# A change to a kernel

A Trainium2 kernel in Tile. Each change is traced through the code before it is run; then its result is given, and at the end why.

## The reference

~~~python
import numpy as np
import jax
import jax.numpy as jnp
def _softmax(x, axis=-1):
    return jax.nn.softmax(x, axis=axis)
def _gelu(x):
    return jax.nn.gelu(x, approximate=True)
def _silu(x):
    return jax.nn.silu(x)
def _sigmoid(x):
    return jax.nn.sigmoid(x)
def _layernorm(x, axis=-1, eps=1e-5):
    m = jnp.mean(x, axis=axis, keepdims=True)
    v = jnp.var(x, axis=axis, keepdims=True)
    return (x - m) / jnp.sqrt(v + eps)
def _scatter_add(tgt, idx, src, axis=0):
    return tgt.at[idx].add(src)
def _segment_sum(src, seg, n):
    return jax.ops.segment_sum(src, seg, n)
kernel_name = 'mk_conv_preact_d1_conv_nchw512_2eafdf'
def setup_inputs(seed: int = 0):
    np.random.seed(seed)
    _w = jnp.asarray
    def _rec_inputs():
        import jax
        import jax.numpy as jnp
        _gk = jax.random.key(seed)
        x = -0.0002928 + 1 * jax.random.normal(jax.random.fold_in(_gk, 1), (8, 512, 32, 32), jnp.float32)
        return x
    x = _rec_inputs()
    def _L0_conv_setup():
        import jax, jax.numpy as jnp
        import numpy as np
        B, C1, C2, N, F, HEADS, E = (8, 512, 512, 2, 32, 4, 0.5)
        C = int(C2 * E)
        HD = C // HEADS
        BN_EPS = 0.001
        def conv2d(x, w, pad):
            return jax.lax.conv_general_dilated(x, w, (1, 1), [(pad, pad), (pad, pad)], dimension_numbers=('NCHW', 'OIHW', 'NCHW'))
        def bn_eval(x, p):
            g, b, m, v = p
            s = (g / jnp.sqrt(v + BN_EPS))[:, None, None]
            return (x - m[:, None, None]) * s + b[:, None, None]
        def cbs(x, w, p, pad):
            return jax.nn.silu(bn_eval(conv2d(x, w, pad), p))
        def bot_attention(x, qkv_w, rw, rh):
            b, c, h, w = x.shape
            hw = h * w
            qkv = conv2d(x, qkv_w, 0).reshape(b, 3, HEADS, HD, hw)
            q, k, v = (qkv[:, 0], qkv[:, 1], qkv[:, 2])
            r = (rw + rh).reshape(1, HEADS, HD, hw)
            logits = jnp.einsum('bhdi,bhdj->bhij', q, k + r) * HD ** (-0.5)
            a = jax.nn.softmax(logits, axis=-1)
            out = jnp.einsum('bhij,bhdj->bhdi', a, v)
            return out.reshape(b, c, h, w)
        key = jax.random.key(seed)
        ks = iter(jax.random.split(key, 32))
        def nrm(shape, s=0.05):
            return jax.random.normal(next(ks), shape, jnp.float32) * s
        def bnp(cc):
            return jnp.stack([1.0 + 0.1 * jax.random.normal(next(ks), (cc,), jnp.float32), 0.1 * jax.random.normal(next(ks), (cc,), jnp.float32), 0.1 * jax.random.normal(next(ks), (cc,), jnp.float32), 0.5 + jax.random.uniform(next(ks), (cc,), jnp.float32)])
        return {'x': jax.random.normal(next(ks), (B, C1, F, F), jnp.float32), 'cv1_w': nrm((2 * C, C1, 1, 1)), 'cv1_bn': bnp(2 * C), 'cv2_w': nrm((C2, (2 + N) * C, 1, 1)), 'cv2_bn': bnp(C2), 'm_cv1_w': nrm((N, C, C, 3, 3)), 'm_cv1_bn': jnp.stack([bnp(C) for _ in range(N)]), 'm_qkv_w': nrm((N, 3 * C, C, 1, 1)), 'm_rw': jax.random.normal(next(ks), (N, 1, HEADS, HD, 1, F), jnp.float32), 'm_rh': jax.random.normal(next(ks), (N, 1, HEADS, HD, F, 1), jnp.float32), 'm_cv2_w': nrm((N, C, C, 1, 1)), 'm_cv2_bn': jnp.stack([bnp(C) for _ in range(N)])}
    _L0_conv_all = _L0_conv_setup()
    _L0_conv_in = {k: v for k, v in _L0_conv_all.items() if k in ('cv1_w', 'cv1_bn', 'cv2_w', 'cv2_bn', 'm_cv1_w', 'm_cv1_bn', 'm_qkv_w', 'm_rw', 'm_rh', 'm_cv2_w', 'm_cv2_bn', )}
    del _L0_conv_all
    return {
        "x": x,
        "L0_conv_cv1_w": _L0_conv_in["cv1_w"],
        "L0_conv_cv1_bn": _L0_conv_in["cv1_bn"],
        "L0_conv_cv2_w": _L0_conv_in["cv2_w"],
        "L0_conv_cv2_bn": _L0_conv_in["cv2_bn"],
        "L0_conv_m_cv1_w": _L0_conv_in["m_cv1_w"],
        "L0_conv_m_cv1_bn": _L0_conv_in["m_cv1_bn"],
        "L0_conv_m_qkv_w": _L0_conv_in["m_qkv_w"],
        "L0_conv_m_rw": _L0_conv_in["m_rw"],
        "L0_conv_m_rh": _L0_conv_in["m_rh"],
        "L0_conv_m_cv2_w": _L0_conv_in["m_cv2_w"],
        "L0_conv_m_cv2_bn": _L0_conv_in["m_cv2_bn"],
    }
def reference(x, L0_conv_cv1_w, L0_conv_cv1_bn, L0_conv_cv2_w, L0_conv_cv2_bn, L0_conv_m_cv1_w, L0_conv_m_cv1_bn, L0_conv_m_qkv_w, L0_conv_m_rw, L0_conv_m_rh, L0_conv_m_cv2_w, L0_conv_m_cv2_bn):
    import jax
    import jax.numpy as jnp
    def _L0_conv_ref(x, cv1_w, cv1_bn, cv2_w, cv2_bn, m_cv1_w, m_cv1_bn, m_qkv_w, m_rw, m_rh, m_cv2_w, m_cv2_bn):
        import jax, jax.numpy as jnp
        import numpy as np
        B, C1, C2, N, F, HEADS, E = (8, 512, 512, 2, 32, 4, 0.5)
        C = int(C2 * E)
        HD = C // HEADS
        BN_EPS = 0.001
        def conv2d(x, w, pad):
            return jax.lax.conv_general_dilated(x, w, (1, 1), [(pad, pad), (pad, pad)], dimension_numbers=('NCHW', 'OIHW', 'NCHW'))
        def bn_eval(x, p):
            g, b, m, v = p
            s = (g / jnp.sqrt(v + BN_EPS))[:, None, None]
            return (x - m[:, None, None]) * s + b[:, None, None]
        def cbs(x, w, p, pad):
            return jax.nn.silu(bn_eval(conv2d(x, w, pad), p))
        def bot_attention(x, qkv_w, rw, rh):
            b, c, h, w = x.shape
            hw = h * w
            qkv = conv2d(x, qkv_w, 0).reshape(b, 3, HEADS, HD, hw)
            q, k, v = (qkv[:, 0], qkv[:, 1], qkv[:, 2])
            r = (rw + rh).reshape(1, HEADS, HD, hw)
            logits = jnp.einsum('bhdi,bhdj->bhij', q, k + r) * HD ** (-0.5)
            a = jax.nn.softmax(logits, axis=-1)
            out = jnp.einsum('bhij,bhdj->bhdi', a, v)
            return out.reshape(b, c, h, w)
        t = cbs(x, cv1_w, cv1_bn, 0)
        ys = [t[:, :C], t[:, C:]]
        for i in range(N):
            yi = ys[-1]
            z = cbs(yi, m_cv1_w[i], m_cv1_bn[i], 1)
            z = bot_attention(z, m_qkv_w[i], m_rw[i], m_rh[i])
            z = jax.nn.silu(bn_eval(conv2d(z, m_cv2_w[i], 0), m_cv2_bn[i]))
            ys.append(yi + z)
        return cbs(jnp.concatenate(ys, axis=1), cv2_w, cv2_bn, 0)
    def _gn(v, G=32, eps=1e-5):
        B_, C_, H_, W_ = v.shape
        g = v.reshape(B_, G, C_ // G, H_, W_)
        m = jnp.mean(g, axis=(2, 3, 4), keepdims=True)
        s = jnp.var(g, axis=(2, 3, 4), keepdims=True)
        return ((g - m) / jnp.sqrt(s + eps)).reshape(v.shape)
    def _ln_c(v, eps=1e-6):
        m = jnp.mean(v, axis=1, keepdims=True)
        s = jnp.var(v, axis=1, keepdims=True)
        return (v - m) / jnp.sqrt(s + eps)
    def _ln_t(v, eps=1e-5):
        m = jnp.mean(v, axis=-1, keepdims=True)
        s = jnp.var(v, axis=-1, keepdims=True)
        return (v - m) / jnp.sqrt(s + eps)
    def _to_tokens(v):
        B_, C_, H_, W_ = v.shape
        return v.reshape(B_, C_, H_ * W_).transpose(0, 2, 1)
    def _from_tokens(t, like):
        B_, C_, H_, W_ = like.shape
        return t.transpose(0, 2, 1).reshape(B_, C_, H_, W_)
    x = x + _L0_conv_ref(_gn(x), L0_conv_cv1_w, L0_conv_cv1_bn, L0_conv_cv2_w, L0_conv_cv2_bn, L0_conv_m_cv1_w, L0_conv_m_cv1_bn, L0_conv_m_qkv_w, L0_conv_m_rw, L0_conv_m_rh, L0_conv_m_cv2_w, L0_conv_m_cv2_bn)
    return x
~~~

## The kernel

This version passes the check below. Parts that the changes do not touch are left out, as marked.

~~~python
from contextlib import ExitStack, nullcontext
from types import SimpleNamespace
import concourse.bass as bass
import concourse.tile as tile
from concourse import mybir
from concourse._compat import with_exitstack
from concourse.bass import ts
from concourse.masks import make_identity
F32 = mybir.dt.float32
I32 = mybir.dt.int32
AF = mybir.ActivationFunctionType
ALU = mybir.AluOpType
# ... lines 13 to 19 left out
HD = 64
# ... lines 21 to 38 left out
):
# ... lines 40 to 42 left out
    N, C = m_cv1_w.shape[:2]
    F = m_rw.shape[2]
    NX = C1 // P
# ... lines 46 to 49 left out
    NH = HW // HALF
    ROWS = HALF // F
    SCALE = HD**-0.5
    NT = F // 4
    TILES = NT * NT
    G = 2
    NP = B // G
    NI = 3
    CPS = ((0, 5), (1, 2), (3, 4))
    RING = 10
    NG = NM * NH
    KB, CO = (2 + N) * NM // 2, C2 // 2
    assert B % G == 0 and NP >= 2 and N == 2
    const = ctx.enter_context(tc.tile_pool(name="const", bufs=1))
# ... lines 64 to 66 left out
    def load_x(pool, b, c, bufs):
        xt = pool.tile([P, HW], F32, tag="x", name="x", bufs=bufs)
        src = x[b, ts(c, P), :] if isinstance(b, int) else x[bass.ds(b, 1), ts(c, P), :][0]
        nc.sync.dma_start(xt, src)
        return xt
# ... lines 72 to 79 left out
    Y1, Y2 = ypad[:G], ypad[G:]
# ... lines 81 to 92 left out
    xs = [load_x(act, 0, c, NX) for c in range(NX // 2)]
# ... lines 94 to 102 left out
    NBN = 2 * NM + 2 * N * NM + NO
# ... lines 104 to 107 left out
        at = bn_at
# ... lines 109 to 113 left out
    bn_m2 = [bn_slot(m_cv2_bn[n], NM) for n in range(N)]
# ... lines 115 to 158 left out
    def make_sq(n, tiles, sums):
        blocks = [[t.rearrange("p (w c o) -> p c w o", w=3, c=NM)[:, o] for t in tiles] for o in range(NM)]
        last = sums_of(blocks, sums)
# ... lines 162 to 206 left out
    def loader(key):
        kind = key[0]
        if kind == "u":
            _, n, oc, i, cp = key
            w = ring([P, NM, 2, 2, P], "u")
            nc.sync.dma_start(w, u_dram[n][oc][i][cp])
        elif kind == "sq":
            _, n, _, j = key
# ... lines 215 to 230 left out
    def feed(keys):
        for key in keys:
            if key not in fed:
                fed[key] = loader(key)
# ... lines 235 to 237 left out
    def units(n):
        return [("u", n, oc, i, cp) for oc in range(NM) for i in range(NI) for cp in (1, 2, 0)]
# ... lines 240 to 243 left out
        for j, (at, size) in enumerate(SQ):
# ... lines 245 to 265 left out
    sh = const.tile([P, NBN], F32, name="sh")
    bh = const.tile([P, NBN], F32, name="bh")
    rstd = const.tile([P, NBN], F32, name="rstd")
    u_dram = [
        [
            [[tc.dram_tile([P, NM, 2, 2, P], F32, name=f"u{n}{oc}{i}{cp}") for cp in range(3)] for i in range(NI)]
# ... lines 272 to 275 left out
    v_dram = [[tc.dram_tile([P, 2, 2 * P], F32, name=f"v{i}{cp}") for cp in range(3)] for i in range(NI)]
# ... lines 277 to 279 left out
    def make_u(n, oc, k, area, full=None):
# ... lines 281 to 283 left out
        for i in (2, 0, 1):
            if i == 0:
                tt(mid[:, 1], g0, g2, ALU.add)
                tt(mid[:, 0], mid[:, 1], g1, ALU.add)
                last = tt(mid[:, 1], mid[:, 1], g1, ALU.subtract)
            elif i == 1:
                stt(mid[:, 1], g2, 4.0, g0, ALU.mult, ALU.add)
                stt(mid[:, 0], g1, 2.0, mid[:, 1], ALU.mult, ALU.add)
                last = stt(mid[:, 1], g1, -2.0, mid[:, 1], ALU.mult, ALU.add)
            rows = raw[:, 0::2] if i == 2 else mid
            c0, c1, c2 = (rows[:, :, c] for c in range(3))
            if full:
                us = [full[i, cp][:, k] for cp in range(3)]
            else:
                us = [ring([P, 2, 2, P], "u_new") for cp in range(3)]
            (u0, u5), (u1, u2), (u3, u4) = ((u[:, :, 0], u[:, :, 1]) for u in us)
            if i < 2:
                yield last
            nc.scalar.activation(u0, c0, AF.Identity, scale=0.25)
# ... lines 303 to 308 left out
            last = stt(u4, c1, -2.0, u4, ALU.mult, ALU.add)
            if not full or k == NM - 1:
                for cp in range(3):
                    dst = u_dram[n][oc][i][cp]
                    nc.gpsimd.dma_start(dst if full else dst[:, k], full[i, cp] if full else us[cp])
            yield last
# ... lines 315 to 333 left out
        a = ap.rearrange("p (h w) -> p h w", w=F) if len(ap.shape) == 2 else ap
        return bass.AP(tensor=a.tensor, offset=a[:, :, 3:].offset, ap=[a.ap[0], a.ap[1], [-1, 4], [4, NT]])
    def inner(yp, c, half):
        return yp[:, 1 + half * ROWS : 1 + (half + 1) * ROWS, c, :]
    def side(yp, half):
# ... lines 339 to 346 stand in the diff
            return ps_big.tile([P, 2, HALF], F32, tag="big", name="p_ps")
        def conv1x1(w_of, rhs_of, nk, ks=None, ps=None, ends=None, by_half=False):
            if ps is None:
                ps = ps_big.tile([P, NH, HALF], F32, tag="big", name="ps")
# ... lines 351 to 353 left out
            for k, half in sorted(order, key=lambda a: a[1]) if by_half else order:
                last_product[0] = nc.tensor.matmul(
# ... lines 356 to 358 left out
        def tiles_in(yp, put, is_=(0, 1, 2), ec=None):
# ... lines 360 to 369 left out
            for i in is_:
# ... lines 371 to 407 left out
                v05, v12, v34 = (put(i, cp) for cp in range(3))
# ... lines 409 to 416 left out
                last = tt(v12[:, 1], a, b, ALU.subtract)
            return last
        def conv3x3(n, vs, u_of, z, groups=G, summed=None):
# ... lines 420 to 426 left out
            for oc in range(NM):
                dst = z[:, oc].rearrange("p g x -> p (g x)").rearrange("p (t r w) -> p r t w", r=4, w=F)
                for i in range(NI):
                    us = u_of(oc, i)
# ... lines 431 to 503 left out
        def over_groups(ps, src):
            for h in range(2):
                r = slice(h * HD, (h + 1) * HD)
                ins = nc.tensor.matmul(ps[r], gmat[r, r], src[r], start=True, stop=True)
            return ins
        def gn_mean(mv, n=NX, pool=ps_big, tag="big"):
# ... lines 510 to 518 left out
        def gn_rstd(dev, n=NX, pool=ps_big, tag="big"):
            ps = pool.tile([P, n], F32, tag=tag, name="gv_ps")
            ins = over_groups(ps, dev)
            gr = small.tile([P, n], F32, tag="gr", name="gr")
            read = nc.vector.tensor_scalar(gr, ps, GN_EPS, None, ALU.add)
            nc.gpsimd.tensor_tensor(gr, gr, mhalf[:, :n], ALU.pow)
            return gr, ins, read
        def stats_by_act(mv, xts):
            n = len(xts)
            total = small.tile([P, n], F32, tag="gr", name="total")
            mean = small.tile([P, n], F32, tag="gm", name="mean")
            square = small.tile([P, n], F32, tag="dev", name="square")
            def each(func, to, **kw):
                for c in range(n):
                    bias = {k: v[:, c : c + 1] for k, v in kw.items()}
                    junk = act.tile([P, HW], F32, tag="acc", name="junk", bufs=2)
                    nc.scalar.activation(junk, xts[c], func, accum_out=to[:, c : c + 1], **bias)
            each(AF.Identity, total)
            nc.vector.tensor_scalar(mean, total, -1.0 / HW, None, ALU.mult)
            each(AF.Square, square, bias=mean)
            nc.vector.tensor_scalar(mv[:, :, 0], total, 1.0 / HW, None, ALU.mult)
            nc.vector.tensor_scalar(mv[:, :, 1], square, 1.0 / HW, None, ALU.mult)
        def group_norm_part(xts, by_act=False):
            n = len(xts)
            mv = small.tile([P, n, 2], F32, tag="mv", name="mv", bufs=2)
            if by_act:
                stats_by_act(mv, xts)
            else:
                for c in range(n):
                    gn_stats(mv, c, xts[c])
# ... lines 549 to 551 left out
            gr, multiplied, read = gn_rstd(dev, n, ps_av, "av")
            shift = small.tile([P, n], F32, tag="dev", name="shift")
            nc.gpsimd.tensor_tensor(shift, gm, gr, ALU.mult)
            shifted = nc.gpsimd.tensor_scalar(shift, shift, -1.0, None, ALU.mult)
            for c in range(n):
                for half in range(NH):
                    part = xts[c][:, ts(half, HALF)]
                    applied = nc.scalar.activation(
                        part, part, AF.Identity, scale=gr[:, c : c + 1], bias=shift[:, c : c + 1]
                    )
            yield multiplied, read, applied, shifted
        def group_norm(xts):
            mv = small.tile([P, NX, 2], F32, tag="mv", name="mv", bufs=2)
            for c in range(NX):
                gn_stats(mv, c, xts[c])
                yield
            gm, dev, _ = gn_mean(mv)
            yield
            gr, _, _ = gn_rstd(dev)
            shift = small.tile([P, NX], F32, tag="dev", name="shift")
            nc.gpsimd.tensor_tensor(shift, gm, gr, ALU.mult)
# ... lines 573 to 579 stand in the diff
            kr = act.tile([P, NM, HW], F32, tag="k", name="kr")
            vT = act.tile([P, NJ, C], F32, tag="v", name="vT")
            def qk(c):
                for which in (1, 0):
                    o = which * C + c * P
# ... lines 585 to 587 left out
                    for half in range(NH):
# ... lines 589 to 591 left out
                        dst = img(kr[:, c, ts(half, HALF)])
                        rw = rw_sb[:, n, c, :].unsqueeze(1).to_broadcast([P, ROWS, F])
                        rh = rh_sb[:, n, c, ts(half, ROWS)].unsqueeze(2).to_broadcast([P, ROWS, F])
                        nc.vector.tensor_tensor(dst, img(ps[:, half, :]), rw, ALU.add)
                        nc.vector.tensor_tensor(dst, dst, rh, ALU.add)
# ... lines 597 to 613 left out
        def first_sum(z):
            t = act.tile([P, 2, HALF], F32, tag="pt", name="t_z", bufs=n_pt)
            nc.vector.tensor_tensor(t[:, 0], z[:, 0, ts(1, HALF)], z[:, 0, ts(0, HALF)], ALU.subtract)
            return t
        def project_strassen(n, z, w, t, early=None, middle=None):
# ... lines 619 to 622 left out
            def kept(name):
                a = act.tile([P, 2, HALF], F32, tag="pt", name=name, bufs=n_pt)
# ... lines 625 to 643 left out
            for c in range(NM):
                rs.append(act.tile([P, HW], F32, tag="pt", name="r_in", bufs=n_pt))
                nc.sync.dma_start(rs[c], r_dram[n][c])
            def add_r(c, half, src=None):
                dst = kr[:, c, ts(half, HALF)]
                return tt(dst, dst if src is None else src, rs[c][:, ts(half, HALF)], ALU.add)
# ... lines 650 to 652 left out
            t34 = act.tile([P, 2, HALF], F32, tag="pt", name="t_z", bufs=n_pt)
# ... lines 654 to 664 left out
            q0, _, v0 = places(0, 0)
# ... lines 666 to 692 left out
            with tc.issue_after(freed.ins):
                tt(v3, v2, v_of(m5_v), ALU.add)
                last = tt(v2, v2, v_of(ps_v[:, 0]), ALU.subtract)
            with tc.issue_after(last.ins):
                tt(k1, k1, u[:, 1], ALU.add)
                last = add_r(0, 1)
            with tc.issue_after(last.ins):
# ... lines 700 to 705 left out
        def attention_fast(qkv, ao, at, behind, at_once=False):
            q, kr, vT, later = qkv
            behind.get(-1, lambda: None)()
# ... lines 709 to 713 left out
            def logits(pair):
# ... lines 715 to 717 left out
                for i, (_, j) in enumerate(pair):
                    pt = act.tile([P, 2, HALF], F32, tag="pt", name="pt", bufs=n_pt)
                    pts[pair[0]].append(pt)
                    ps = ps_big.tile([P, 2, HALF], F32, tag="big", name="l_ps")
                    for hd in range(2):
                        r = slice(hd * HD, (hd + 1) * HD)
                        for kh in range(2):
                            o = j * P + kh * HD
                            nc.tensor.matmul(
# ... lines 727 to 733 stand in the diff
                if j0 == 0 and g == 1:
                    accs[g] = None
                    return exp
                return add_up(pair)
            def add_up(pair):
                g, j0 = pair[0]
                pt = pts[pair[0]]
                if j0 == 0:
                    accs[g] = act.tile([P, 2, HALF], F32, tag="acc", name="acc", bufs=2)
                    return nc.vector.tensor_tensor(accs[g], pt[0], pt[1], ALU.add)
                for i in range(PAIR):
                    ins = nc.vector.tensor_tensor(accs[g], accs[g], pt[i], ALU.add)
                return ins
            def times_v(pair):
                g, j0 = pair[0]
                c, half = groups[g]
                pt = pts.pop(pair[0])
                if j0 == 0:
                    avs[g] = ps_av.tile([P, 2, HALF], F32, tag="av", name="av_ps")
                for i, (_, j) in enumerate(pair):
                    for kh in range(2):
                        r = slice(kh * HD, (kh + 1) * HD)
                        for hd in range(2):
                            o = c * P + hd * HD
                            nc.tensor.matmul(
                                avs[g][hd * HD : (hd + 1) * HD, kh, :], vT[r, j, o : o + HD],
                                pt[i][r, hd, :], start=(j == 0), stop=(j == NJ - 1),
                            )
                if j0 + PAIR == NJ:
                    av = avs.pop(g)
                    dst = ao[:, c, ts(half, HALF)]
                    nc.scalar.copy(dst, av[:, 0])
                    evicted[0] = nc.vector.tensor_tensor(dst, av[:, 1], dst, ALU.add)
# ... lines 767 to 781 left out
            def last_sums(g):
# ... lines 783 to 792 left out
                rows = [act.tile([P, HALF], F32, tag="h", name="s_row", bufs=2) for _ in range(2)]
# ... lines 794 to 816 left out
            def scale(g, rs):
                c, half = groups[g]
                dst = ao[:, c, ts(half, HALF)]
# ... lines 820 to 846 left out
            if not at_once:
                with tc.issue_after(added.ins):
                    scale(g - 1, rss.pop(g - 1))
                return SimpleNamespace(
                    sums=lambda: s_drams.update({g: sums(g)}),
                    spread=lambda: rss.update({g: spread(g, s_drams[g])}),
                    scale=lambda: scale(g, rss.pop(g)),
# ... lines 854 to 863 left out
        def attention_general(n, z):
# ... lines 865 to 871 left out
            for c in range(NM):
                for ib in range(NIB):
                    sums = small.tile([P, NIC, 2], F32, tag="sums", name="sums")
                    pts = [act.tile([P, NJ, IB], F32, tag="gpt", name="gpt", bufs=2) for _ in range(2)]
                    for ic in range(NIC):
                        i0 = ib * IB + ic * P
                        for hd in range(2):
# ... lines 879 to 888 left out
                            nc.vector.tensor_scalar(nm, nm, SCALE, None, ALU.mult)
                            e = act.tile([P, HW], F32, tag="x", name="e", bufs=NX)
                            nc.scalar.activation(
                                e, flat, AF.Exp, bias=nm, scale=SCALE, accum_out=sums[:, ic, hd : hd + 1]
# ... lines 893 to 919 left out
        def cv1_products(w_of, xts, oc, ks=range(NX), ps=None):
            return conv1x1(
                lambda k: w_of(k)[:, ts(oc, P)], lambda k, half: xts[k][:, ts(half, HALF)], NX, ks, ps, (0, NX - 1)
            )
        def cv1(w_of, xts, y0s, y1, ocs, begun={}):
            for oc in ocs:
                ks = range(NX // 2 if oc in begun else 0, NX)
                ps = cv1_products(w_of, xts, oc, ks, begun.get(oc))
                for half in range(NH):
                    dst = y0s[half][:, oc, :] if oc < NM else inner(y1, oc - NM, half)
                    silu(planes(dst), natural(ps[:, half, :]), bn_cv1 + oc)
        def m2(n, ao, yi, dst_of):
            pss = [ps_big.tile([P, NH, HALF], F32, tag="big", name="m2_ps") for _ in range(NM)]
            for half in range(NH):
                for oc in range(NM):
                    for k in range(NM):
                        nc.tensor.matmul(
                            pss[oc][:, half, :], m2_sb[:, n, k, ts(oc, P)], ao[:, k, ts(half, HALF)],
                            start=(k == 0), stop=(k == NM - 1),
                        )
# ... lines 940 to 946 stand in the diff
            return conv1x1(lambda k: w_of(k)[:, ts(oc, P)], rhs_of, (2 + N) * NM, ks, ps, ends, by_half)
        def product(ps, w, rhs, parts=(0, 1), onto=False, outs=(0, 1)):
            for part in parts:
                for o in outs:
# ... lines 951 to 957 left out
        def strassen(b, ws, top, tags, tile_of):
# ... lines 959 to 986 left out
            def finish(i, src):
                o, half = blocks[i]
                for at in range(2):
                    t = act.tile([P, HALF], F32, tag="t", name="c_out", bufs=4)
                    silu(from_planes(t), by_slot(src[:, at, :]), bn_cv2 + 2 * o + at)
# ... lines 992 to 1023 left out
        def strassen_cv1(w, xts, y0s, y1, t_tile):
            b11, b12, b21, b22 = (
                [xts[2 * i + c][:, ts(half, HALF)] for c in range(2)] for i in range(2) for half in range(NH)
# ... lines 1027 to 1041 left out
            def to(dst, ps):
                if len(dst.shape) == 3:
                    nc.scalar.copy(planes(dst.rearrange("p c f -> p (c f)")), natural(ps.rearrange("p c f -> p (c f)")))
                    return dst
                for c in range(2):
                    nc.scalar.copy(planes(dst[:, c]), natural(ps[:, c]))
                return dst
# ... lines 1049 to 1052 left out
            def go_on():
                to(y0_2, product(w["s4"], b22))
                ps = product(w["12"], b21, kept["ps"])
                for oc in range(NM):
                    silu(planes(y0s[0][:, oc, :]), natural(ps[:, oc, :]), bn_cv1 + oc)
            def sums():
                kept["t"] = t1, t2, t3, t4 = [t_tile() for _ in range(4)]
# ... lines 1060 to 1065 left out
            def rest(i):
                t = [kept["t"][i][:, c] for c in range(2)]
                ps = product(w[("s1", "s2", "s3", "22")[i]], t)
                if i < 2:
                    kept[("m5", "m6")[i]] = to(spare("x", NX), ps)
# ... lines 1071 to 1073 left out
                tt(kept["m1"], kept["m6"], kept["m1"], ALU.add)
                tt(y0_2, y0_2, kept["m1"], ALU.add)
                tt(y0_2, y0_2, kept["m5"], ALU.add)
            def add_y1():
                tt(y1_2, y1_2, img2(kept["m1"]), ALU.add)
# ... lines 1079 to 1085 stand in the diff
                return last
            return begin, go_on, sums, rest, add_y0, add_y1, finish
        def cv2_part(w_of, rhs_of, oc, tag):
            ps = cv2_products(w_of, rhs_of, oc, range(2 * NM), ends=(0, 2 * NM - 1))
            part = act.tile([P, HW], F32, tag=tag, name="part")
# ... lines 1091 to 1093 left out
        def cv2(b, w_of, rhs_of, parts=None):
# ... lines 1095 to 1108 left out
            for _ in range(4):
                residual()
            done = 0
            for oc in range(NO):
                ks = range(2 * NM if parts else 0, (2 + N) * NM)
                ps = cv2_products(w_of, rhs_of, oc, ks, ends=(ks[0], ks[-1]), by_half=oc == NO - 1)
                for n, size in enumerate(sizes(oc)):
                    _, at, _ = places[done]
                    final = parts and oc == NO - 1
                    t = act.tile([P, HALF], F32, tag=("h", "h", "rs")[n] if final else "h", name="t", bufs=4 if final and n == 2 else 2)[:, :size]
                    src = ps[:, at // HALF, at % HALF : at % HALF + size]
                    if parts:
                        part = parts[oc][:, at : at + size]
                        nc.vector.tensor_tensor(part, src, part, ALU.add)
                        src = part
                    silu(from_planes(t), by_slot(src), bn_cv2 + oc)
# ... lines 1125 to 1130 left out
    small = fast.enter_context(tc.tile_pool(name="small", bufs=4))
    ps_big = fast.enter_context(tc.tile_pool(name="ps_big", bufs=3, space=PSUM))
    ps_av = fast.enter_context(tc.tile_pool(name="ps_av", bufs=1, space=PSUM))
# ... lines 1134 to 1139 left out
        for half in range(NH):
            nc.gpsimd.dma_start(y0_dram[b][half], y0s[half])
        nc.gpsimd.dma_start(y1_dram[b], inside(y1))
    def load_tops(b, y1=None):
        y0s = [act.tile([P, NM, HALF], F32, tag="x", name="y0_in", bufs=NX) for _ in range(NH)]
        for half in range(NH):
# ... lines 1146 to 1148 left out
        y1s = [act.tile([P, ROWS, NM, F], F32, tag="x", name="y1_in", bufs=NX) for _ in range(NH)]
        for half in range(NH):
            nc.sync.dma_start(y1s[half].rearrange("p h c w -> p (h c w)"), y1_dram[b][:, ts(half, NM * HALF)])
        return [[img2(y0s[half]), y1s[half].rearrange("p h c w -> p c h w")] for half in range(NH)]
    def v_units():
        vs = {}
        for i in range(NI):
            if i == 2:
                both = act.tile([P, 2, 2, G, 2 * P], F32, tag="v", name="v_in")
            for cp in range(3):
                if i < 2:
                    vs[i, cp] = act.tile([P, 2, G, 2 * P], F32, tag="pt", name="v_in", bufs=6)
                elif cp < 2:
                    vs[i, cp] = both[:, cp]
                else:
                    vs[i, cp] = act.tile([P, 2, G, 2 * P], F32, tag="x", name="v_in", bufs=NX)
        return vs
    def putter(vs, g):
        return lambda i, cp: vs[i, cp][:, :, g]
    Y0S, Y1S = range(NM), range(NM, 2 * NM)
    Y_ORDER = [*Y1S, *Y0S]
    loaded = s.table_of(AF.Silu)
# ... lines 1171 to 1173 left out
    _, _, (_, read, _, _) = s.group_norm_part(xs[: NX // 2])
    norm = s.group_norm_part(xs[NX // 2 :])
    chunk = make_u(0, 1, 0, areas[0, 1, 0])
    with tc.issue_after(read.ins):
        with tc.issue_after(loaded.ins):
            for _ in range(2):
                made = next(chunk)
        next(norm)
    with tc.issue_after(made.ins):
        for _ in range(3):
            made = next(chunk)
    begun = {}
    def begin(oc, ks):
        begun[oc] = s.cv1_products(w1_of, xs, oc, ks, begun.get(oc))
        return s.last_product[0]
    first = begin(Y_ORDER[0], [0])
    with tc.issue_after(first.ins), tc.issue_after(made.ins):
        averaged = next(norm)
    with tc.issue_after(averaged.ins):
# ... lines 1193 to 1196 left out
    with tc.issue_after(first.ins):
        multiplied, _, applied, shifted = next(norm)
    with tc.issue_after(multiplied.ins):
        begin(Y_ORDER[1], [1])
        begin(Y_ORDER[2], range(NX // 2))
    with tc.issue_after(made.ins), tc.issue_after(shifted.ins):
# ... lines 1203 to 1205 left out
        for _ in range(2):
            made = next(chunk)
    with tc.issue_after(made.ins):
        nc.vector.tensor_tensor(sh, bnp[:, :, 0], rstd, ALU.mult)
        nc.vector.tensor_tensor(bh, bnp[:, :, 2], sh, ALU.mult)
        nc.vector.tensor_tensor(bh, bnp[:, :, 1], bh, ALU.subtract)
        for at in bn_m1:
            last = nc.vector.tensor_scalar(sh[:, at : at + NM], sh[:, at : at + NM], 1 / 36, None, ALU.mult)
    with tc.issue_after(last.ins), tc.issue_after(applied.ins):
        norm = s.group_norm_part(xs_second, by_act=True)
        next(norm)
# ... lines 1217 to 1219 left out
    with tc.issue_after(made.ins):
        averaged = next(norm)
        multiplied, _, applied, shifted = next(norm)
    with tc.issue_after(averaged.ins):
        for i in (2, 0, 1):
            for cp in range(3):
                first_units[i, cp] = ring([P, NM, 2, 2, P], "u_new")
# ... lines 1227 to 1230 left out
    s.cv1(w1_of, xs, y0s, Y1[0], Y_ORDER, begun)
    keep_y(0, y0s, Y1[0])
    for n in range(N):
        load_m2(n)
    rooms = [inside(yp) for yp in Y2]
# ... lines 1236 to 1239 left out
        for room in rooms for j in range(2)
    ]
    y0s = new_y0()
    s.cv1(w1_of, xs_second, y0s, Y1[1], Y_ORDER)
    keep_y(1, y0s, Y1[1])
# ... lines 1245 to 1252 stand in the diff
        fed["u", 0, 0, i, cp] = u
    for p in range(NP):
        ia, ib = G * p, G * p + 1
        more = p + 1 < NP
        direct = p == 0
        at_of = lambda b, n: (b * N + n) * NM * NH
        def u_of(n):
            return lambda oc, i: [take(("u", n, oc, i, cp)) for cp in range(3)]
        def new_z():
            return act.tile([P, NM, G, HW], F32, tag="z", name="z")
        def t_pt():
            return act.tile([P, NM, HALF], F32, tag="pt", name="t_x", bufs=6)
# ... lines 1265 to 1271 left out
        def next_cv1(which, xts, y1, b):
            y0s = new_y0()
            nothing = lambda: None
            if direct:
                ws = [take(("w1", which, j)) for j in range(2)]
                one = lambda oc: s.cv1(lambda k: ws[k // 2][:, k % 2], xts, y0s, y1, [oc])
# ... lines 1278 to 1282 left out
            f = s.strassen_cv1(take_blocks("sw", None, which, SW_NAMES), xts, y0s, y1, t_qk)
# ... lines 1284 to 1289 left out
        feed(units(0) + sqs(0, 0))
        z = new_z()
        t = s.conv3x3(0, vs, u_of(0), z, summed=z[:, :, 0])
        xs = norm = None
        if more:
            xs = [load_x(act, ia + 2, c, NX) for c in range(NX)]
            norm = s.group_norm(xs)
            feed(cv1_keys(0))
        feed(sqs(0, 1))
# ... lines 1299 to 1302 left out
        def filters(keys):
            for oc, k, at in keys:
                yield from make_u(1, oc, k, load_raw(1, oc, k, Y2[at]))
        def step_norm():
            next(norm, None) if norm else None
        def step_u():
            next(more_u, None)
        def begin_cv1(which, y1, b):
            def run():
                nonlocal nxt
                if more:
# ... lines 1314 to 1334 stand in the diff
            q_sums = [act.tile([P, 2, 3, P], F32, tag=tag, name="sq_new") for tag in ("p1", "p2")]
            before = behind[3, 2]
            behind[3, 2] = lambda: (before(), make_sq(1, q_tiles, [t[:, j] for t in q_sums for j in range(2)]))
        end = s.attention_fast(qkv, z[:, :, 0], at_of(ia, 0), behind)
        for made in more_u:
            pass
        v_new = {}
        def put_away(i, cp):
            v_new[i, cp] = t = act.tile([P, 2, 2 * P], F32, tag="t", name="v_new", bufs=4)
            return t
        def store(i):
            for cp in range(3):
                nc.gpsimd.dma_start(v_dram[i][cp], v_new.pop((i, cp)))
# ... lines 1348 to 1350 left out
        def m2_a():
            return s.m2(0, z[:, :, 0], Y1[0], lambda oc, half: inner(Y2[0], oc, half))
        if more and not direct:
# ... lines 1354 to 1360 left out
            end.scale()
            last = m2_a()
            for i in range(2, 4):
                nxt.rest(i)
            with tc.issue_after(last.ins):
                t = s.first_sum(z[:, :, 1])
# ... lines 1367 to 1376 stand in the diff
        else:
            t = s.first_sum(z[:, :, 1])
            if more:
                nxt.go_on()
            def middle():
                end.spread()
                end.scale()
                m2_a()
                if more:
# ... lines 1386 to 1410 stand in the diff
            def run():
# ... lines 1412 to 1419 stand in the diff
            tops = load_tops(ib, Y1[1])
            top_w = [take(("w2", j)) for j in range(2)]
            w2_top = lambda k: top_w[k // 2][:, k % 2]
            ys = {0: tops}
# ... lines 1424 to 1428 left out
            behind[NG] = parts_of([0])
            behind[NG + 1] = parts_of([1])
        end = s.attention_fast(qkv, z[:, :, 1], at_of(ib, 0), behind, at_once=True)
        for made in more_u:
# ... lines 1433 to 1448 stand in the diff
        feed(units(1) + sqs(1, 0))
        z = new_z()
        t = s.conv3x3(1, vs, u_of(1), z, summed=z[:, :, 0])
        feed(sqs(1, 1))
# ... lines 1453 to 1457 left out
        behind = {NG: start_b}
        if more:
            behind |= {(1, 1): nxt.adds, (2, 1): nxt.adds2}
        if p == 0:
            halves = load_halves()
            behind[1] = lambda: make_sw(halves)
        end = s.attention_fast(qkv, z[:, :, 0], at_of(ia, 1), behind)
        if more:
            y3a = [held("p3"), held("p4")]
        else:
            y3a = [act.tile([P, NM, HALF], F32, tag="x", name="y_half", bufs=NX) for _ in range(NH)]
        def middle():
            end.spread()
            end.scale()
            s.m2(1, z[:, :, 0], Y2[0], lambda oc, half: img(y3a[half][:, oc, :]))
# ... lines 1473 to 1480 stand in the diff
        ws = sums1 = None
        if p == 0:
            ws = {name: load_ws(name) for name in ("21", "22", "11", "12")}
            new, sums1, sums2 = make_ws(ws)
            ws |= new
            w_of = lambda name: ws[name]
        else:
            feed([("ws", p, name) for name in WS_NAMES])
# ... lines 1489 to 1493 left out
        if more:
            feed(units(0)[:3])
        top = load_tops(ia, None if more else Y1[0])
# ... lines 1497 to 1503 left out
        if more:
# ... lines 1505 to 1507 left out
        a1, a1_more, a2, a3 = s.strassen(ia, w_of, top, tags_a, tile_of)
        behind = {NG: a1}
        if p == 0:
            behind |= {0: sums1, 1: sums2}
        end = s.attention_fast(qkv, z[:, :, 1], at_of(ib, 1), behind)
# ... lines 1513 to 1517 left out
        end.scale()
        last = s.m2(1, z[:, :, 1], Y2[1], lambda oc, half: img(y3b[:, half, oc, :]))
        a3([[side(Y2[0], half), img2(y3a[half])] for half in range(NH)])
        bottom = [[side(Y2[1], half), img2(y3b[:, half])] for half in range(NH)]
        if more:
# ... lines 1523 to 1527 left out
            vs = v_units()
            ecs = [{}, {}]
            for g in range(G):
                s.tiles_in(Y1[g], putter(vs, g), [0, 1], ecs[g])
            b3(bottom)
            feed(units(0))
            for g in range(G):
                s.tiles_in(Y1[g], putter(vs, g), [2], ecs[g])
# ... lines 1536 to 1553 left out
    with tc.If(held_all < P):
        with ExitStack() as gs:
            g_act = gs.enter_context(tc.tile_pool(name="g_act", bufs=1))
# ... lines 1557 to 1562 left out
            with tc.For_i(0, B, 1) as b:
                xts = [load_x(g_act, b, c, NX) for c in range(NX)]
# ... lines 1565 to 1597 left out
def _laid_out(inputs):
    import numpy as np
    a = {k.removeprefix("L0_conv_"): np.asarray(v) for k, v in inputs.items()}
    b, c1, f, _ = a["x"].shape
# ... lines 1602 to 1634 left out
~~~

## The check

Each version is built for the chip and then run in the instruction-level simulator with its race detector on. The run must end, and the outputs must be finite and agree with the reference within bounds. A version can fail by a data race, a semaphore race, a deadlock, NaN or inf, wrong values, a read of memory that it has not written, or a refusal by the build. The simulator fills memory that was never written with NaN and refuses most reads of bytes that still belong to an earlier tile. Tile gives a tile its slot at its first write; tiles of one tag take their slots in the order in which the code first writes them, while other ready work may be reordered; a deadlock over slots is found when the kernel is built. The race detector takes semaphore waits and drains, with what follows from them, as order. Queue order serves between TensorE's matmuls and transposes, except in the row-tile case below; on another engine it does not order a compute instruction's write after an earlier compute instruction's read, whatever the distance. It also counts as data races, when nothing orders them, two engines on one PSUM bank and 32-partition quadrant, reads included; two matmuls from different row tiles of one tiling mode into one bank and quadrant; and two Pool instructions in which different Q7 cores both read or both write the same 16 partitions, the cores being counted from each operand's start partition. A wait on an engine's compute instruction covers its earlier compute instructions. Most reads of SBUF or PSUM bytes last written under another tensor's name are refused, padding included.

## Change 1, to the kernel above

~~~diff
--- before.py
+++ after.py
@@ -339,8 +339,14 @@
         return yp[:, 1 + half * ROWS : 1 + (half + 1) * ROWS].rearrange("p h c w -> p c h w")
     def stages(act, small, ps_big, ps_av, n_pt):
         def silu(dst, src, k):
-            return nc.scalar.activation(dst, src, AF.Silu, scale=sh[:, k : k + 1], bias=bh[:, k : k + 1])
-        silu_in, last_product = [], [None]
+            silued[0] = nc.scalar.activation(
+                dst, src, AF.Silu, scale=sh[:, k : k + 1], bias=bh[:, k : k + 1]
+            )
+            return silued[0]
+        silu_in, last_product, silued, last_exp, m2_silu = [], [None], [None], [None], [None]
+        def exp_table():
+            with tc.issue_after(silued[0].ins):
+                table_of(AF.Exp)
         def table_of(func):
             return nc.scalar.activation(spare, zero, func)
         def big():
@@ -573,7 +579,10 @@
             nc.gpsimd.tensor_scalar(shift, shift, -1.0, None, ALU.mult)
             yield
             for c in range(NX):
-                nc.scalar.activation(xts[c], xts[c], AF.Identity, scale=gr[:, c : c + 1], bias=shift[:, c : c + 1])
+                with tc.issue_after(last_exp[0].ins) if last_exp[0] else nullcontext():
+                    nc.scalar.activation(
+                        xts[c], xts[c], AF.Identity, scale=gr[:, c : c + 1], bias=shift[:, c : c + 1]
+                    )
                 yield
         def project(n, z, w):
             q = act.tile([P, NM, HW], F32, tag="q", name="q")
@@ -727,7 +736,7 @@
                                 ps[kh * HD : (kh + 1) * HD, hd, :], kr[r, c, o : o + HD],
                                 q[r, c, ts(half, HALF)], start=True, stop=True,
                             )
-                    exp = nc.scalar.activation(pt, ps, AF.Exp, scale=SCALE)
+                    last_exp[0] = exp = nc.scalar.activation(pt, ps, AF.Exp, scale=SCALE)
                 if pair is pairs[-1]:
                     with tc.issue_after(exp.ins):
                         silu_in.append(table_of(AF.Silu))
@@ -940,7 +949,7 @@
             for half in range(NH):
                 for oc in range(NM):
                     t = act.tile([P, HALF], F32, tag="t", name="t", bufs=4)
-                    silu(t, pss[oc][:, half, :], bn_m2[n] + oc)
+                    m2_silu[0] = silu(t, pss[oc][:, half, :], bn_m2[n] + oc)
                     last = nc.vector.tensor_tensor(dst_of(oc, half), img(t), inner(yi, oc, half), ALU.add)
             return last
         def cv2_products(w_of, rhs_of, oc, ks, ps=None, ends=None, by_half=False):
@@ -1079,7 +1088,7 @@
                 tt(y1_1, y1_2, y1_1, ALU.subtract)
                 return tt(y1_2, y1_2, img2(kept["m5"]), ALU.add)
             def finish():
-                with tc.issue_after(silu_in[-1].ins):
+                with tc.issue_after(silu_in[-1].ins), tc.issue_after(m2_silu[0].ins):
                     for dst, bn in ((y1_1, bn_cv1 + NM), (y1_2, bn_cv1 + NM), (y0_2, bn_cv1)):
                         for oc in range(NM):
                             last = silu(dst[:, oc], dst[:, oc], bn + oc)
@@ -1245,8 +1254,9 @@
     vs = v_units()
     with tc.issue_after(made.ins):
         ecs = [{}, {}]
-        for g, i in ((0, 0), (0, 1), (1, 0), (1, 1), (0, 2), (1, 2)):
-            last = s.tiles_in(Y1[g], putter(vs, g), [i], ecs[g])
+        for i in range(NI):
+            for g in range(G):
+                last = s.tiles_in(Y1[g], putter(vs, g), [i], ecs[g])
     with tc.issue_after(last.ins):
         make_sq(0, tiles, sums)
     for (i, cp), u in first_units.items():
@@ -1314,21 +1324,22 @@
                     nxt = next_cv1(which, xs, y1, b)
                     nxt.begin()
             return run
-        def hooks(norms, every=1, extra={}):
+        def hooks(norms, us=(), extra={}):
             calls = {}
             for g in range(NG):
                 for at in range(4):
                     key = (g, at) if at else g
                     calls[key] = [step_norm] if key in norms else []
-                    if (4 * g + at) % every == 0:
+                    if 4 * g + at in us:
                         calls[key].append(step_u)
                     if key in extra:
                         calls[key].append(extra[key])
             return {key: (lambda fs: lambda: [f() for f in fs])(fs) for key, fs in calls.items()}
-        NORMS = ((0, 3), (1, 1), (1, 3), (2, 1), (2, 2), (2, 3), 3, (3, 1), (3, 2), (3, 3))
+        NORM_A = ((0, 2), (0, 3), (1, 1), (1, 2), (1, 3), 2, (2, 1), (2, 2), (2, 3), 3)
+        NORM_B = ((0, 2), (0, 3), (1, 2), (1, 3), 2, (2, 1), (2, 2), (2, 3))
         if p == 0:
             more_u = filters([(0, 0, 0)])
-        behind = hooks(NORMS, 2) | {NG: begin_cv1(0, Y1[0], ia + 2)}
+        behind = hooks(NORM_A, range(0, 16, 2)) | {NG: begin_cv1(0, Y1[0], ia + 2)}
         if p == 0:
             q_tiles = [act.tile([P, 3 * C], F32, tag=tag, name="qkv_raw") for tag in ("p3", "p4")]
             load_qkv(1, q_tiles)
@@ -1367,10 +1378,7 @@
                 nxt.adds2()
             nxt.finish()
             nxt.keep()
-            with tc.issue_after(s.silu_in[-1].ins):
-                s.table_of(AF.Exp)
-            xs = [load_x(act, ia + 3, c, NX) for c in range(NX)]
-            norm = s.group_norm(xs)
+            s.exp_table()
             feed(cv1_keys(1))
             feed(units(1)[:6])
             qkv = s.project_strassen(0, z[:, :, 1], take_blocks("sq", 0, 1, SQ_NAMES), t)
@@ -1386,25 +1394,29 @@
                     for i in range(2, 4):
                         nxt.rest(i)
                     nxt.keep()
-                with tc.issue_after(s.silu_in[-1].ins):
-                    s.table_of(AF.Exp)
+                s.exp_table()
             if not more:
                 feed(units(1)[:6])
             qkv = s.project_strassen(
                 0, z[:, :, 1], take_blocks("sq", 0, 1, SQ_NAMES), t, early=end.sums, middle=middle
             )
-            norm = None
-            if more:
+            if p == 0:
                 make_r(1, load_r(1))
-                for _ in range(12):
-                    step_u()
-                xs = [load_x(act, ia + 3, c, NX) for c in range(NX)]
-                norm = s.group_norm(xs)
                 feed(cv1_keys(1))
-                feed(units(1)[:6])
         def tiles_later(i):
             s.tiles_in(Y2[0], put_away, [i], ec)
             store(i)
+        norm = None
+        if p == 0:
+            for _ in range(16):
+                step_u()
+            feed(units(1)[:6])
+        tiles_later(1)
+        if more:
+            xs = [load_x(act, ia + 3, c, NX) for c in range(NX)]
+            norm = s.group_norm(xs)
+            for _ in range(2):
+                step_norm()
         parts = {}
         ys = {}
         def parts_of(ocs):
@@ -1412,8 +1424,7 @@
                 for oc in ocs:
                     parts[oc] = s.cv2_part(w2_top, rhs_direct, oc, f"p{oc + 1}")
             return run
-        extra = {i: (lambda i: lambda: tiles_later(i))(i) for i in range(NI)}
-        behind = hooks(NORMS, 1, {(0, 2): extra[0], (1, 2): extra[1], (2, 2): extra[2]}) | {
+        behind = hooks(NORM_B, range(8, 16), {1: lambda: tiles_later(2)}) | {
             NG: begin_cv1(1, Y1[1], ia + 3), NG + 1: lambda: nxt.go_on()
         }
         if not more:
@@ -1433,16 +1444,17 @@
             pass
         if more:
             nxt.sums()
+        vs = v_units()
+        for i in range(1, NI):
+            for cp in range(3):
+                nc.sync.dma_start(vs[i, cp][:, :, 0], v_dram[i][cp])
+        s.tiles_in(Y2[0], putter(vs, 0), [0])
         last = s.m2(0, z[:, :, 1], Y1[1], lambda oc, half: inner(Y2[1], oc, half))
         if more:
             for i in range(4):
                 nxt.rest(i)
         else:
             parts_of([2, 3])()
-        vs = v_units()
-        for i in range(NI):
-            for cp in range(3):
-                nc.sync.dma_start(vs[i, cp][:, :, 0], v_dram[i][cp])
         with tc.issue_after(last.ins):
             s.tiles_in(Y2[1], putter(vs, 1))
             end.check()
@@ -1473,8 +1485,7 @@
             if more:
                 nxt.finish()
                 nxt.keep()
-            with tc.issue_after(s.silu_in[-1].ins):
-                s.table_of(AF.Exp)
+            s.exp_table()
         qkv = s.project_strassen(
             1, z[:, :, 1], take_blocks("sq", 1, 1, SQ_NAMES), t, early=end.sums, middle=middle
         )
~~~

### Trace

1. Hunks in order.
 - `silu` records its instruction in `silued`. `exp_table` is new, as are the cells `last_exp` and `m2_silu`.
 - `group_norm` places each Identity behind the last exp.
 - `attention_fast` records the exp, and `m2` records its silu.
 - `finish` gains a second edge.
 - The first transform loop becomes i-major.
 - `hooks` takes a set of step indices. NORM_A and NORM_B replace NORMS.
 - Both branches drop the early loads of xs and call `exp_table`.
 - `tiles_later(1)` and two norm steps move ahead of the second attention, and `tiles_later(2)` goes to key 1.
 - `v_units()` and its DMAs (tags pt, v, x) move ahead of `m2`, and i = 0 is computed straight into vs.
 - `middle` of block 1 calls `exp_table`.

2. Can a new name be read while unset? `silued[0].ins` is first used by `exp_table` after `m2_a()` in both branches, and `m2` always calls `silu`. `m2_silu[0]` is used in `finish`, which is printed after `last = m2_a()` in the first branch and after `s.m2(1, ...)` in the later `middle`. `last_exp[0]` is guarded by a conditional with `nullcontext()`, which is imported. Each call of `stages` has its own cells, so the general path finds None there. All three are closed by those lines.

3. Can a new order edge form a cycle? Each edge goes from an instruction already traced to a later one. Exp → Identity: the exps do not depend on the xs being normalised. Last m2 silu → finish silus: `m2` needs ao and yi, not the outputs of `finish`. Last silu → Exp table: the table activation touches only `spare` and `zero`. Every edge joins two ScalarE instructions and points forward in the trace. No cycle appears.

4. Is the normalisation complete before `begin`? `group_norm` yields 4 times for statistics, once after the mean, once after shift and 4 times in the Identity loop: 10.
 - NORM_A lists (0,2), (0,3), (1,1), (1,2), (1,3), 2, (2,1), (2,2), (2,3), 3, which is 10. The tenth `next` ends after xts[3] is applied.
 - NORM_B lists 8, and `for _ in range(2): step_norm()` adds 2, again 10. First trip: xs[0] statistics. At (0,2) and (0,3): xs[2] and xs[3]. At (1,2) the mean, at (1,3) rstd, then 2, (2,1), (2,2), (2,3) apply.
 
 `begin_cv1` sits at NG, later than both. Integer key 2 is newly relied upon. The dispatch of the hooks is left out; integer keys 0, 1 and 3 were used by the old code in the same form. `step_norm` reads `norm` late, so the reset to None followed by the new generator is seen.

5. Are the filters of block 1 in DRAM before they are read? For p = 0, the A hooks keep 8 steps: the old `% 2 == 0` gives 0, 2, ..., 14, the same as `range(0, 16, 2)`. Afterwards 16 steps run before `feed(units(1)[:6])`, where 12 ran before. Those six units are oc 0, i 0 and 1. More generator steps precede the feed than in the passing order, so every write that came before it still does. The rest run at indices 8..15 and in `for made in more_u`, before `feed(units(1) + ...)`. The feed still follows `feed(cv1_keys(1))`, so the weight ring holds the same tiles while later u_new tiles are made.

6. Which passes take which branch? NP is 4. p = 0 and p = 3 take the else branch, and p = 1, 2 take the first. Within the else branch `more` equals p == 0, so `if p == 0` for `make_r` matches the old `if more`. p = 3 feeds units under `if not more`, p = 1, 2 in their own branch, p = 0 in the new block. No pass lacks the feed, and `xs` is loaded once where `more` holds.

7. Are the v tiles complete? Old: i = 0, 1, 2 all through v_dram. New: `tiles_later(1)` and `tiles_later(2)` write v_dram[1] and v_dram[2], and the reading loop is `range(1, NI)`. For i = 0, `s.tiles_in(Y2[0], putter(vs, 0), [0])` writes `vs[0, cp][:, :, 0]`, a [P, 2, 256] view, the shape of `v_new`. Group 1 comes from `s.tiles_in(Y2[1], putter(vs, 1))`. Nothing reads v_dram[0]. Key 1 exists in `calls` as g = 1, at = 0, so the extra is attached. Y2[0] is written by `m2_a`, which precedes `tiles_later(1)` in every branch, and nothing printed writes it again before the i = 0 transform.

8. Does the cache `ec` allow 1 before 0? The body of `tiles_in` is mostly left out, so how it fills the cache is not visible. The call with `[0]` passes no `ec`, as the Y2[1] call also does. `put` is asked per i in `v05, v12, v34 = (put(i, cp) ...)`. Nothing printed ties the cache to i = 0.

9. Does the early `v_units` deadlock on slots?
 - pt: 6 tiles of 6 bufs. The pts of the attention are popped in `times_v`, and `at_once=True` ends that attention first. Neither `sums`, on `t_qk`, nor `parts_of`, on p tags, shows a pt tile.
 - v: `both` waits for vT, last read by the finished attention.
 - x, p = 1, 2: xs holds 4. `nxt.sums()` is traced before, and `rest` multiplies `kept["t"]`, so xs slots can be freed without `rest`. Then v22, m5 and m6 take 3 of 4. All coexisted before too, since `adds` comes after the conv.
 - x, p = 0: the direct `one(oc)` calls in `rest` may still read all four xs. Then the v22 DMA on the sync queue waits for those matmuls. They need w1, already taken, PSUM, and the destinations. None is produced by that DMA, so the wait is one-way.
 - x, p = 3: the two y0 tops and v22 make 3 of 4; `parts_of([2, 3])` then releases the tops.

10. Does the t tag block? `put_away` makes 3 tiles of 4 bufs and `store` sends them straight off from Pool. `m2` later takes t tiles once those DMAs finish. No tile that `put_away` makes is held across a call of `tiles_later`. The DMA skill page says a dependent DMA needs the completion semaphore; Tile supplies it between the v_dram store and the load on the sync queue, since both name `v_dram[i][cp]`.

11. The i-major first loop touches the same six (g, i) pairs. Both `ecs` entries were live together in the old order as well, at (1, 1) before (0, 2). The pt tiles are first written as i = 0 and then i = 1, and 6 fit 6. `last` is now (2, g = 1), also the final pair before.

12. Weighing. Arithmetic is unchanged, counts of yields and stores agree, and order edges point forward. The riskiest new access is vs[2, 2] in tag x ahead of `rest`. It is closed by `nxt.sums()` preceding it and by the direct `rest` not needing that DMA. What remains open is the unseen fill of `ec` and unseen temporaries in `rest`. The forecast is a pass, with a slot deadlock as the main alternative.

Verdict before the run: it passes the check (chance of passing: 77 in 100).

### Result

The version passed the check. It also gave the right result on a Trainium2 chip.

## Why change 1 passed

A near version produced NaN or inf:

~~~text
NonfiniteError: u1001_150 has 65536 nan elements, 50%
~~~

From that version to this one:

~~~diff
--- before.py
+++ after.py
@@ -1404,5 +1404,4 @@
                 make_r(1, load_r(1))
                 feed(cv1_keys(1))
-                feed(units(1)[:6])
         def tiles_later(i):
             s.tiles_in(Y2[0], put_away, [i], ec)
@@ -1412,4 +1411,5 @@
             for _ in range(16):
                 step_u()
+            feed(units(1)[:6])
         tiles_later(1)
         if more:
~~~

The place most easily broken is the read of `u_dram[1]` at p = 0. `feed(units(1)[:6])` loads oc 0, i = 0 and 1, three cp each. Those tensors are written by `make_u`, advanced by `step_u` and by the drain loops `for made in more_u`. Without `full`, each chunk stores only `dst[:, k]`, half of a tile of shape [P, NM, 2, 2, P].

`filters([(0, 0, 0)])` covers k = 0. The k = 1 half comes from a later chunk, whose key list is left out. The yields give 2 + 3 + 3 = 8 per chunk, so 16 steps finish two chunks; the old 12 finished one.

The near version traced the feed before the 16 steps. The tile holds 128 × 1024 = 131072 elements; the reported 65536 NaN, 50%, is exactly one k half. The message names `u1001_150`, which fits u, n 1, oc 0, i 0, cp 1 under `name=f"u{n}{oc}{i}{cp}"` (the suffix reading is likely). A load traced before its store gets no dependency on it and reads unwritten DRAM. The rule, tracing order decides, comes from the code and message. The moved feed puts the store first. Other risks, such as the early `v_units()`, show no failure in this run.

The trace in hindsight. Step 5 decided it: it kept the filter steps ahead of the feed.

Step 4, "Integer key 2 is newly relied upon", is false: key 2 has index 8, and `(4 * g + at) % every == 0` already put `step_u` there.

Step 7's "nothing printed writes it again" overlooks `load_raw(1, oc, k, Y2[at])`; the later key list is left out, so it was unproved. Step 8 rested on the unseen body of `tiles_in`, and step 9 partly on unseen temporaries. The pass, in the simulator and on the chip, settles the doubts about `ec` and slots for this version.

To carry over. When a prefetch is moved around a generator that writes its DRAM source, count the generator's steps to the last store of each tile, every k slice included, and check that they are traced before the load.
